# Row-send schedule on the Pool queue moved one tile slot earlier and evened out, with the first step-table work moved forward on the tensor and vector engines

A Trainium2 kernel in raw Bass, reviewed for correctness before it was run.

## The reference

~~~python
import numpy as np
import jax
import jax.numpy as jnp
def _softmax(x, axis=-1):
    return jax.nn.softmax(x, axis=axis)
def _gelu(x):
    return jax.nn.gelu(x, approximate=True)
def _silu(x):
    return jax.nn.silu(x)
def _sigmoid(x):
    return jax.nn.sigmoid(x)
def _layernorm(x, axis=-1, eps=1e-05):
    m = jnp.mean(x, axis=axis, keepdims=True)
    v = jnp.var(x, axis=axis, keepdims=True)
    return (x - m) / jnp.sqrt(v + eps)
def _scatter_add(tgt, idx, src, axis=0):
    return tgt.at[idx].add(src)
def _segment_sum(src, seg, n):
    return jax.ops.segment_sum(src, seg, n)
kernel_name = 'mk_audio_tower_d1_tok_audfeat768_r4_b19ad9'
def setup_inputs(seed: int=0):
    np.random.seed(seed)
    _w = jnp.asarray
    def _rec_inputs():
        import jax
        import jax.numpy as jnp
        _rk = jax.random.key(seed)
        x = -0.000183583 + 0.999963 * jax.random.normal(jax.random.fold_in(_rk, 1), (32, 125, 192), jnp.float32)
        return x
    x = _rec_inputs()
    def _L0_tok_setup():
        import jax, jax.numpy as jnp
        import numpy as np
        KEEP_RATIO = 0.7
        key = jax.random.key(seed)
        kx, kw = jax.random.split(key)
        B, N, D = (32, 1024, 192)
        x = jax.random.normal(kx, (B, N, D), dtype=jnp.float32)
        w = jax.random.normal(kw, (D, 1), dtype=jnp.float32) * (1.0 / np.sqrt(D))
        b = jnp.zeros((1,), dtype=jnp.float32)
        return {'x': x, 'w': w, 'b': b}
    _L0_tok_all = _L0_tok_setup()
    _L0_tok_in = {k: v for k, v in _L0_tok_all.items() if k in ('w', 'b')}
    del _L0_tok_all
    def _L0_attn_setup():
        import jax, jax.numpy as jnp
        import numpy as np
        NUM_HEADS = 12
        S_BITS = 4
        ZP = 128.0
        def fq_act(t, s):
            q = jnp.clip(jnp.round(t / s) + ZP, 0.0, 255.0)
            return (q - ZP) * s
        def fq_weight(w, s):
            sc = s[:, None]
            return jnp.clip(jnp.round(w / sc), -128.0, 127.0) * sc
        def log_int_softmax(x, scale, bits=S_BITS):
            x_int = x / scale
            x_int = x_int - jnp.max(x_int, axis=-1, keepdims=True)
            n = 30.0
            x0_int = jnp.floor(-0.6931 / scale)
            x_int = jnp.maximum(x_int, n * x0_int)
            q = jnp.floor(x_int / x0_int)
            r = x_int - x0_int * q
            c0 = 0.35815147
            b_int = jnp.floor(0.96963238 / c0 / scale)
            c_int = jnp.floor(1.0 / c0 / (scale * scale))
            z = r * (r + b_int) + c_int
            exp_int = jnp.maximum(jnp.floor(z * jnp.exp2(n - q)), 0.0)
            exp_sum = jnp.sum(exp_int, axis=-1, keepdims=True)
            ratio = jnp.round(exp_sum / jnp.maximum(exp_int, 1.0))
            big = jnp.floor(jnp.log2(ratio))
            big = big + jnp.where(ratio - jnp.exp2(big) >= jnp.exp2(big - 1.0), 1.0, 0.0)
            qmax = 2.0 ** bits
            out = jnp.exp2(-jnp.clip(big, 0.0, qmax - 1.0))
            return jnp.where((big >= qmax) | (exp_int == 0.0), 0.0, out)
        key = jax.random.key(seed)
        ks = jax.random.split(key, 5)
        B, N, C = (32, 197, 192)
        x = jax.random.normal(ks[0], (B, N, C), jnp.float32)
        w_qkv = jax.random.normal(ks[1], (3 * C, C), jnp.float32) * 0.02
        b_qkv = jax.random.normal(ks[2], (3 * C,), jnp.float32) * 0.02
        w_proj = jax.random.normal(ks[3], (C, C), jnp.float32) * 0.02
        b_proj = jax.random.normal(ks[4], (C,), jnp.float32) * 0.02
        sw_qkv = jnp.max(jnp.abs(w_qkv), axis=1) / 127.0
        sw_proj = jnp.max(jnp.abs(w_proj), axis=1) / 127.0
        s_a1 = jnp.array([4.4 / 255.0], jnp.float32)
        s_attn = jnp.array([3.0 / 255.0], jnp.float32)
        s_a2 = jnp.array([1.0 / 255.0], jnp.float32)
        s_a3 = jnp.array([0.25 / 255.0], jnp.float32)
        return {'x': x, 'w_qkv': w_qkv, 'b_qkv': b_qkv, 'w_proj': w_proj, 'b_proj': b_proj, 'sw_qkv': sw_qkv, 'sw_proj': sw_proj, 's_a1': s_a1, 's_attn': s_attn, 's_a2': s_a2, 's_a3': s_a3}
    _L0_attn_all = _L0_attn_setup()
    _L0_attn_in = {k: v for k, v in _L0_attn_all.items() if k in ('w_qkv', 'b_qkv', 'w_proj', 'b_proj', 'sw_qkv', 'sw_proj', 's_a1', 's_attn', 's_a2', 's_a3')}
    del _L0_attn_all
    def _L0_ffn_setup():
        import jax, jax.numpy as jnp
        import numpy as np
        B, S, H = (2, 256, 192)
        E, K, I = (16, 4, 192)
        ALPHA, LIMIT, EPS = (1.702, 7.0, 1e-05)
        def _swiglu(h):
            x_glu, x_lin = jnp.split(h, 2, axis=-1)
            x_glu = jnp.minimum(x_glu, LIMIT)
            x_lin = jnp.clip(x_lin, -LIMIT, LIMIT)
            return x_glu * jax.nn.sigmoid(ALPHA * x_glu) * (x_lin + 1.0)
        key = jax.random.key(seed)
        ks = jax.random.split(key, 7)
        x = jax.random.normal(ks[0], (B, S, H), dtype=jnp.float32)
        scale = jnp.ones((H,), jnp.float32)
        gate_w = jax.random.normal(ks[1], (E, H), jnp.float32) * 0.02
        gate_b = jnp.zeros((E,), jnp.float32)
        w1 = jax.random.normal(ks[2], (E, H, 2 * I), jnp.float32) * 0.02
        b1 = jax.random.normal(ks[3], (E, 2 * I), jnp.float32) * 0.02
        w2 = jax.random.normal(ks[4], (E, I, H), jnp.float32) * 0.02
        b2 = jax.random.normal(ks[5], (E, H), jnp.float32) * 0.02
        return {'x': x, 'scale': scale, 'gate_w': gate_w, 'gate_b': gate_b, 'w1': w1, 'b1': b1, 'w2': w2, 'b2': b2}
    _L0_ffn_all = _L0_ffn_setup()
    _L0_ffn_in = {k: v for k, v in _L0_ffn_all.items() if k in ('scale', 'gate_w', 'gate_b', 'w1', 'b1', 'w2', 'b2')}
    del _L0_ffn_all
    return {'x': x, 'L0_tok_w': _L0_tok_in['w'], 'L0_tok_b': _L0_tok_in['b'], 'L0_attn_w_qkv': _L0_attn_in['w_qkv'], 'L0_attn_b_qkv': _L0_attn_in['b_qkv'], 'L0_attn_w_proj': _L0_attn_in['w_proj'], 'L0_attn_b_proj': _L0_attn_in['b_proj'], 'L0_attn_sw_qkv': _L0_attn_in['sw_qkv'], 'L0_attn_sw_proj': _L0_attn_in['sw_proj'], 'L0_attn_s_a1': _L0_attn_in['s_a1'], 'L0_attn_s_attn': _L0_attn_in['s_attn'], 'L0_attn_s_a2': _L0_attn_in['s_a2'], 'L0_attn_s_a3': _L0_attn_in['s_a3'], 'L0_ffn_scale': _L0_ffn_in['scale'], 'L0_ffn_gate_w': _L0_ffn_in['gate_w'], 'L0_ffn_gate_b': _L0_ffn_in['gate_b'], 'L0_ffn_w1': _L0_ffn_in['w1'], 'L0_ffn_b1': _L0_ffn_in['b1'], 'L0_ffn_w2': _L0_ffn_in['w2'], 'L0_ffn_b2': _L0_ffn_in['b2']}
def reference(x, L0_tok_w, L0_tok_b, L0_attn_w_qkv, L0_attn_b_qkv, L0_attn_w_proj, L0_attn_b_proj, L0_attn_sw_qkv, L0_attn_sw_proj, L0_attn_s_a1, L0_attn_s_attn, L0_attn_s_a2, L0_attn_s_a3, L0_ffn_scale, L0_ffn_gate_w, L0_ffn_gate_b, L0_ffn_w1, L0_ffn_b1, L0_ffn_w2, L0_ffn_b2):
    import jax
    import jax.numpy as jnp
    def _L0_tok_ref(x, w, b):
        import jax, jax.numpy as jnp
        import numpy as np
        KEEP_RATIO = 0.7
        scores = jnp.einsum('bnd,do->bn', x, w) + b[0]
        N = x.shape[1]
        k = int(round(N * KEEP_RATIO))
        _, idx = jax.lax.top_k(scores, k)
        return jnp.take_along_axis(x, idx[:, :, None], axis=1)
    def _L0_attn_ref(x, w_qkv, b_qkv, w_proj, b_proj, sw_qkv, sw_proj, s_a1, s_attn, s_a2, s_a3):
        import jax, jax.numpy as jnp
        import numpy as np
        NUM_HEADS = 12
        S_BITS = 4
        ZP = 128.0
        def fq_act(t, s):
            q = jnp.clip(jnp.round(t / s) + ZP, 0.0, 255.0)
            return (q - ZP) * s
        def fq_weight(w, s):
            sc = s[:, None]
            return jnp.clip(jnp.round(w / sc), -128.0, 127.0) * sc
        def log_int_softmax(x, scale, bits=S_BITS):
            x_int = x / scale
            x_int = x_int - jnp.max(x_int, axis=-1, keepdims=True)
            n = 30.0
            x0_int = jnp.floor(-0.6931 / scale)
            x_int = jnp.maximum(x_int, n * x0_int)
            q = jnp.floor(x_int / x0_int)
            r = x_int - x0_int * q
            c0 = 0.35815147
            b_int = jnp.floor(0.96963238 / c0 / scale)
            c_int = jnp.floor(1.0 / c0 / (scale * scale))
            z = r * (r + b_int) + c_int
            exp_int = jnp.maximum(jnp.floor(z * jnp.exp2(n - q)), 0.0)
            exp_sum = jnp.sum(exp_int, axis=-1, keepdims=True)
            ratio = jnp.round(exp_sum / jnp.maximum(exp_int, 1.0))
            big = jnp.floor(jnp.log2(ratio))
            big = big + jnp.where(ratio - jnp.exp2(big) >= jnp.exp2(big - 1.0), 1.0, 0.0)
            qmax = 2.0 ** bits
            out = jnp.exp2(-jnp.clip(big, 0.0, qmax - 1.0))
            return jnp.where((big >= qmax) | (exp_int == 0.0), 0.0, out)
        B, N, C = x.shape
        H = NUM_HEADS
        Dh = C // H
        h = x @ fq_weight(w_qkv, sw_qkv).T + b_qkv
        h = fq_act(h, s_a1)
        qkv = h.reshape(B, N, 3, H, Dh).transpose(2, 0, 3, 1, 4)
        q, k, v = (qkv[0], qkv[1], qkv[2])
        attn = jnp.einsum('bhnd,bhmd->bhnm', q, k) * Dh ** (-0.5)
        attn = fq_act(attn, s_attn)
        attn = log_int_softmax(attn, s_attn)
        o = jnp.einsum('bhnm,bhmd->bhnd', attn, v)
        o = o.transpose(0, 2, 1, 3).reshape(B, N, C)
        o = fq_act(o, s_a2)
        o = o @ fq_weight(w_proj, sw_proj).T + b_proj
        return fq_act(o, s_a3)
    def _L0_ffn_ref(x, scale, gate_w, gate_b, w1, b1, w2, b2):
        import jax, jax.numpy as jnp
        import numpy as np
        B, S, H = (2, 256, 192)
        E, K, I = (16, 4, 192)
        ALPHA, LIMIT, EPS = (1.702, 7.0, 1e-05)
        def _swiglu(h):
            x_glu, x_lin = jnp.split(h, 2, axis=-1)
            x_glu = jnp.minimum(x_glu, LIMIT)
            x_lin = jnp.clip(x_lin, -LIMIT, LIMIT)
            return x_glu * jax.nn.sigmoid(ALPHA * x_glu) * (x_lin + 1.0)
        Bx, Sx, Hx = x.shape
        xf = x.astype(jnp.float32)
        t = xf * jax.lax.rsqrt(jnp.mean(xf * xf, axis=-1, keepdims=True) + EPS) * scale
        t = t.reshape(-1, Hx)
        T = t.shape[0]
        g = t @ gate_w.T + gate_b
        vals, idx = jax.lax.top_k(g, K)
        w = jax.nn.softmax(vals, axis=-1) / K
        full_w = jnp.zeros((T, E), jnp.float32).at[jnp.arange(T)[:, None], idx].set(w)
        h = jnp.einsum('th,ehf->tef', t, w1) + b1
        h = _swiglu(h)
        y = jnp.einsum('tei,eih->teh', h, w2) + b2
        out = jnp.einsum('teh,te->th', y, full_w) * K
        return x + out.astype(x.dtype).reshape(Bx, Sx, Hx)
    h = _L0_tok_ref(x, L0_tok_w, L0_tok_b)
    h = h + _L0_attn_ref(_layernorm(h, axis=-1), L0_attn_w_qkv, L0_attn_b_qkv, L0_attn_w_proj, L0_attn_b_proj, L0_attn_sw_qkv, L0_attn_sw_proj, L0_attn_s_a1, L0_attn_s_attn, L0_attn_s_a2, L0_attn_s_a3)
    h = h + _L0_ffn_ref(_layernorm(h, axis=-1), L0_ffn_scale, L0_ffn_gate_w, L0_ffn_gate_b, L0_ffn_w1, L0_ffn_b1, L0_ffn_w2, L0_ffn_b2)
    return h
_drawn_inputs = setup_inputs
def setup_inputs(seed=0):
    import zlib
    import numpy as np
    out = dict(_drawn_inputs(seed))
    spreads = {'L0_ffn_scale': (1.0, 0.6), 'L0_ffn_gate_b': (0.0, 0.8)}
    factors = {'L0_attn_w_qkv': 5.001,
     'L0_attn_b_qkv': 8.0,
     'L0_attn_w_proj': 4.418,
     'L0_attn_b_proj': 2.914,
     'L0_attn_sw_qkv': 23.631,
     'L0_attn_sw_proj': 57.512,
     'L0_ffn_gate_w': 5.461,
     'L0_ffn_w1': 5.118,
     'L0_ffn_b1': 8.0,
     'L0_ffn_w2': 4.99,
     'L0_ffn_b2': 8.0}
    for name, (base, spread) in spreads.items():
        noise = np.random.default_rng([zlib.crc32(name.encode()), seed]).standard_normal(out[name].shape)
        drawn = base * np.exp(spread * noise) if base else spread * noise
        out[name] = jnp.asarray(drawn.astype(out[name].dtype))
    for name, factor in factors.items():
        out[name] = (out[name] * factor).astype(out[name].dtype)
    return out
~~~

## The kernel before

This version passed the check below.

Parts that the change does not touch are left out, as marked.

~~~python
from contextlib import ExitStack
import numpy as np
import concourse.bass as bass
from concourse import mybir
ALU = mybir.AluOpType
ACT = mybir.ActivationFunctionType
AX = mybir.AxisListType.X
F32 = mybir.dt.float32
F16 = mybir.dt.float16
BF16 = mybir.dt.bfloat16
I8 = mybir.dt.int8
I16 = mybir.dt.int16
I32 = mybir.dt.int32
U16 = mybir.dt.uint16
B, N, C = 32, 125, 192
KEEP = 88
H, DH = 12, 16
E, FF = 16, 192
T = B * KEEP
TT = T // 128
NQ = B // 4
NT = 3 * NQ
MAIN = 96
TAIL = 32
HC = 3
CA, CB = 128, C - 128
STEP = 256
TOPK = 4
REGION = T
NBLK = E * REGION // STEP
ROWS = 128 * NT
FILL = 1024
NFILL = -(-(NBLK + 1) * STEP // FILL)
NS = T * TOPK // STEP + E - 1
UNROLL = 8
HEAD = 16
HEADQ = NQ - 2
assert (HEADQ * 4 * KEEP * TOPK - E * (STEP - 1)) // STEP >= HEAD
ROW = 2 * C + 16
OUTSIDE = 65536
XS = 16.0
WS = 64.0
LN_EPS = 1e-5
C0 = 0.35815147
SPREAD = 112
G7 = 7.0 / (1.0 + float(np.exp(-1.702 * 7.0)))
TINY = 2.0 ** -60
NEG = -3.0e38
POS = 3.0e38
RATIO_M = float(np.float32((4.0 / 3.0) * (1.0 - 2.0 ** -9) * (1.0 + 2.0 ** -20))) * 2.0 ** 112
def audio_tower(nc, x, tok_w, tok_b, w_qkv, b_qkv, w_proj, b_proj, sw_qkv, sw_proj, s_a1, s_attn,
                s_a2, s_a3, ffn_scale, gate_w, gate_b, w1, b1, w2, b2, out):
    ctx = ExitStack()
    with ctx:
        def sb(name, shape, dt):
            return ctx.enter_context(nc.sbuf_tensor(name, shape, dt))
        def pb(name, shape, dt):
            return ctx.enter_context(nc.psum_tensor(name, shape, dt))
        def sem(name):
            return ctx.enter_context(nc.semaphore(name))
        out_rows = out.rearrange("b n c -> (b n) c")
        region = nc.dram_tensor("region", (NFILL * FILL // STEP, STEP, ROW), I16, kind="Internal").ap()
        region_rows = region.rearrange("k p c -> (k p) c")
        y_dram = nc.dram_tensor("expert_rows", (ROWS * TOPK, C), F32, kind="Internal").ap()
# ... lines 65 to 67 left out
        def carve(shape, dt, size):
            count = int(np.prod(shape)) * size
            words = (count + 3) // 4
            view = arena[:, used[0]:used[0] + words].bitcast(dt) if dt != F32 else arena[:, used[0]:used[0] + words]
            used[0] += words
            if len(shape) == 2:
                return view.rearrange("p (a b) -> p a b", a=shape[0])
            if len(shape) == 3:
                return view.rearrange("p (a b c) -> p a b c", a=shape[0], b=shape[1])
            return view
# ... lines 78 to 118 left out
        WA = sb("WA", [128, 768 + C], F16)
        WD = sb("WD", [128, 768 + C], F16)
# ... lines 121 to 253 left out
        y_ps = pX[:, 0:2 * C].rearrange("p (j c) -> p j c", j=2)
        names = """tok_loaded small_loaded pads_zeroed nat_loaded nat8 nat_wide zeroed wt_ps wt_done consts
            iota_ready masks_ready
            scored score_ready diag_ready bcast tied ranked picked gathered evac_x stat_a stat_b var1 root1
            norm1 high1 low1 pool_steps xT_tail xr_filled xr_drained qk_cast bias_rows v_cast
            scores_ready u_ready max_ready w_ready g_ready rho_ready pow_ready sq_ready e_ready
            sum_ready sum1_ready ln_ready y_ready ratio_ready rb_ready p_ready pT_ready pTs_ready o_ready
            o8_ready oq_ready proj_ready pr_a resid stats2
            dve_chain root2 var2 ssq2 base_ready norm2 high2 low2 tT_drained ter_copied coeffs
            spread log_ready root_ready
            stage_scaled bias_scaled stage_high stage_low extra_loaded extra_scaled extra_high extra_low extra_zero
            rows_zeroed route_consts masked gsub_ready exp_ready slots_ready
            counted tabs_spread table_cols tabs_ready own_ready weights_ready
            h_ready hl_ready l_done gs_ready a_ready hi_ready lo_ready lot_ready ave_ready te_copied mm2_done y_out dest_ready
            tails_zeroed rk_done scales_ready summed tile_out combined out_stored""".split()
        s = {n: sem(n) for n in names}
        row_sent = [sem(f"row_sent{i}") for i in range(3)]
        meta_loaded = [sem(f"meta_loaded{i}") for i in range(UNROLL)]
        step_loaded = [sem(f"step_loaded{i}") for i in range(UNROLL)]
        y_sent = [sem(f"y_sent{i}") for i in range(4)]
        y_loaded = [sem(f"y_loaded{i}") for i in range(NQ)]
        x_loaded = [sem(f"x_loaded{i}") for i in range(4)]
        stage_loaded = [sem(f"stage_loaded{i}") for i in range(2)]
        K_UQ, K_X, K_IX, K_GB, K_C, K_NB2, K_KK, K_CO, K_TINY = range(9)
        def k(col):
            return kf[:, col:col + 1]
        def low_halves(eng, pairs, full, done):
            eng.tensor_tensor(pairs[:, :, C:256], full[:, :, CA:C], pairs[:, :, CA:C], ALU.subtract).then_inc(done, 1)
            eng.tensor_tensor(pairs[:, :, 256:384], full[:, :, 0:CA], pairs[:, :, 0:CA], ALU.subtract).then_inc(done, 1)
        LAST = NT + 6
        def quad_at(st, phase):
            q = (st - phase) // 3
            return q if (st - phase) % 3 == 0 and 0 <= q < NQ else None
        COEFFS, NORM, TURN, GATE, RANK, SEND = 5, 6, 7, 7, 8, 9
        TAILQ = NQ - 2
        def fill_order():
            order = []
            for st in range(LAST):
                i, nxt = st % 3, st // 3 + 1 < NQ
                if nxt:
                    order += [(st, "qk", 1)] if i == 1 else [(st, "v", 0)] if i == 2 else [(st, "x", 0), (st, "x", 1)]
                    order += [(st, "qk", 2), (st, "qk", 3)] if i == 1 else []
                if nxt and i != 1:
                    order += [(st, "x", 2)] if i == 0 else [(st, "v", 1)]
                if quad_at(st, RANK) is not None:
                    order += [("rank", quad_at(st, RANK))]
                if quad_at(st, TURN) is not None:
                    order += [("rows", quad_at(st, TURN), m) for m in range(2)]
                if nxt and i == 1:
                    order += [(st, "qk", 4)]
                if quad_at(st, GATE) is not None:
                    order += [("gate", quad_at(st, GATE))]
                if nxt and i < 2:
                    order += [(st, "qk", 5 * i)]
            return {name: 11 + n for n, name in enumerate(order)}
        FILLS = fill_order()
        def fill(*name):
            return FILLS[name]
        def sends(st):
            return SENDS[st]
        SENDS, queue = [], []
        for st in range(LAST):
            if st <= NT and quad_at(st, SEND) is not None:
                queue += [(quad_at(st, SEND), n) for n in range(3 * TOPK)]
            if st > NT and quad_at(st, RANK) is not None and quad_at(st, RANK) < NQ - 1:
                queue += [(quad_at(st, RANK), n) for n in range(3 * TOPK)]
            room = 5 if st == NT else len(queue) if st > NT else (3, 3, 6)[st % 3]
            SENDS.append(queue[:room])
            del queue[:room]
        def tile_slots(eng, slot, count=NT + 3):
            for st in range(count):
                slot(st, st, st // 3)
        def turned(q):
            return rT_ps if q < NQ - 1 else rT_last
        def experts_of(q):
            return expert_ps if q < NQ - 1 else expert_last
        COLUMNS = ((0, FF, 0), (FF + CA, 2 * FF, FF), (FF, FF + CA, 2 * CA))
        def step_slots(eng, slot, between=None):
            for st in range(NS + 7):
                slot(st, st, st // UNROLL)
                if between is not None:
                    between(st)
        LASTQ = NQ - 1
        TURN_AT, GATE_AT, RANK_AT, COUNT_AT, SPREAD_AT, WORDS_AT, WEIGH_AT = 2, 4, 5, 6, 7, HEAD + 1, 20
        ROUTE_CONSTS = 38
        def by_half(full):
            return full.rearrange("p k (n j) -> p k j n", j=2)
        def active(st, lag):
            return lag <= st < NS + lag
        block = ctx.enter_context(nc.Block())
        @block.sync
        def _(sp):
            def small(dst, src):
                sp.dma_start(dst, src, allow_slow_non_contiguous=True).then_inc(s["small_loaded"], 16)
            sp.dma_start(wtok[:, :], tok_w.rearrange("c o -> (o c)").partition_broadcast(N)).then_inc(s["tok_loaded"], 16)
            for g in range(4):
                for lo, hi in ((0, SPREAD), (SPREAD, N)):
                    sp.dma_start(x_in[lo:hi, 8 * g:8 * g + 8, :],
                                 x[8 * g:8 * g + 8, lo:hi].rearrange("b n c -> n b c")).then_inc(x_loaded[g], 16)
            for col, v in enumerate((tok_b, s_a1, s_attn, s_a2, s_a3)):
# ... lines 354 to 399 left out
            for m in range(2, E // 2 + 1):
                for f in range(*((0, 24) if m == 2 else (24, 34) if m == 3 else (34, NFILL) if m == 4 else (0, 0))):
                    fill_rows(f)
                if m < E // 2:
                    sp.wait_ge(s["stage_low"], 12 * (m - 1))
                    load_pair(m % 2, 2 * m)
            def sent(quads):
                for r in range(3):
                    sp.wait_ge(row_sent[r], 16 * 12 * len(range(r, quads, 3)))
            sent(HEADQ)
            sp.wait_ge(s["tabs_ready"], 1)
# ... lines 411 to 449 left out
        def _(pool):
# ... lines 451 to 550 left out
            def cast_qk(st, r, c):
                pool.wait_ge(s["xr_drained"], fill(st if c else st - 1, "qk", c) + 1)
                settled()
                pool.tensor_copy((qT, kT)[c // HC][r][:, c % HC, :], qk8[:, c, :]).then_inc(s["qk_cast"], 1)
            def low_rows(q):
                pool.wait_ge(s["high2"], q + 1)
                low_halves(pool, rows[q % 3], tn, s["low2"])
            def send_row(q, n):
                i, m = n // TOPK, n % TOPK
                pool.wait_ge(s["slots_ready"], q + 1)
                pool.wait_ge(s["low2"], 2 * q + 2)
                pool.indirect_dma_start(region_rows, bass.IndirectOffsetOnAxis(ap=slots[q % 3][:, i, m:m + 1], axis=0),
                                        rows[q % 3][:, i, :].bitcast(I16), None, bounds_check=E * REGION - 1,
                                        oob_is_err=False).then_inc(row_sent[q % 3], 16)
            def cast_v(q, r, h, at):
                pool.wait_ge(s["xr_drained"], at + 1)
                settled()
                for b in range(2):
                    pool.tensor_copy(vq[r][:, 2 * h + b, :, 0:DH],
                                     v8[0:MAIN, 2 * h + b, :].rearrange("p (h d) -> p h d", d=DH)).then_inc(s["v_cast"], 1)
            low_x(0)
            low_x(1)
            def slot(st, n, q):
                i, rn = st % 3, (st // 3 + 1) % 2
                pending = list(sends(st))
                def send(count):
                    for q_, n_ in pending[:count]:
                        send_row(q_, n_)
                    del pending[:count]
                if pending and pending[0] == (0, 0):
                    pool.wait_ge(s["rows_zeroed"], 16 * NFILL + 64)
                if quad_at(st, TURN) is not None and quad_at(st, TURN) < TAILQ:
                    low_rows(quad_at(st, TURN))
                if st <= NT:
                    send((3, 0, 3)[i] if st < NT else 2)
                if 2 <= st <= NT + 1:
                    pool.wait_ge(s["o8_ready"], n - 1)
                    if st >= 3:
                        pool.wait_ge(s["proj_ready"], n - 2)
                    settled()
                    pool.tensor_copy(oq[:, :], o8[:, :]).then_inc(s["oq_ready"], 1)
                if i == 0 and st < NT:
                    low_pair(q, q * 2, st // 3 % 2, st == 0,
                             [sum(q_ % 3 == ring for t in range(st + 1) for q_, _ in sends(t)) for ring in range(3)])
                if st // 3 + 1 < NQ:
                    if i == 1:
                        for c in range(2 * HC):
                            cast_qk(st, rn, c)
                            if 1 <= c <= 3:
                                send(1)
                    if i == 2:
                        send(1)
                        cast_v(q + 1, rn, 0, fill(st, "v", 0))
                        cast_v(q + 1, rn, 1, fill(st, "v", 1))
                        send(1)
                if i == 2 and st // 3 + 2 < NQ:
                    low_x(q + 2)
                send(len(pending))
            tile_slots(pool, slot)
            def send_rows(st, p, it):
                b = (st - 7) % 4
                if active(st, 7):
                    pool.wait_ge(s["y_out"], p - 6)
                    pool.wait_ge(s["dest_ready"], p - 6)
                    settled()
                    for j in range(2):
                        pool.indirect_dma_start(y_dram, bass.IndirectOffsetOnAxis(ap=dest[(st - 7) % 8][:, j:j + 1], axis=0),
                                                ysb[b][:, j, :], None, bounds_check=ROWS * TOPK - 1,
                                                oob_is_err=False).then_inc(y_sent[b], 16)
            def last_quad(st):
                if 7 <= st < 7 + 3 * TOPK // 2:
                    for n in (2 * (st - 7), 2 * (st - 7) + 1):
                        send_row(LASTQ, n)
            step_slots(pool, send_rows, last_quad)
        @block.scalar
        def _(act):
            act.wait_ge(s["zeroed"], 8)
            act.wait_ge(s["nat8"], 8)
            act.activation(w_wide[:, :, 0:C], w_i8, ACT.Copy).then_inc(s["nat_wide"], 1)
            act.activation(w_wide[:, :, C:256], w_i8[:, :, CA:C], ACT.Copy).then_inc(s["nat_wide"], 1)
            for j in range(2):
                act.activation(wp_wide[:, j, :, 0:DH], wp_i8[:, j, :].rearrange("p (h d) -> p h d", d=DH),
                               ACT.Copy).then_inc(s["nat_wide"], 1)
            act.wait_ge(s["wt_ps"], 3)
            for dst, src in ((WA, wT_ps[0]), (WD, wT_ps[1])):
                act.activation(dst[:, 0:768].rearrange("p (g d) -> p g d", d=32)[:, :, 0:DH],
                               src[:, 0:2 * C].rearrange("p (g d) -> p g d", d=DH), ACT.Copy).then_inc(s["wt_done"], 1)
                act.activation(dst[:, 768:768 + C], src[:, 2 * C:3 * C], ACT.Copy).then_inc(s["wt_done"], 1)
# ... lines 639 to 728 left out
            def slot(st, n, q):
# ... lines 730 to 769 left out
                if i == 2 and st // 3 + 2 < NQ:
                    high_x(q + 2)
                if quad_at(st, NORM) is not None:
                    high_rows(quad_at(st, NORM))
                if quad_at(st, TURN) is not None:
                    last_rows(quad_at(st, TURN))
                if nxt and i == 1:
                    quant_qk(q + 1, 4, fill(st, "qk", 4))
                if quad_at(st, COEFFS) is not None:
                    row_log(quad_at(st, COEFFS))
                if st < NT:
                    act.wait_ge(s["e_ready"], n + 1)
# ... lines 782 to 784 left out
                if st < NT:
                    act.wait_ge(s["ln_ready"], n + 1)
                    act.activation(S_sq[:, :, :], S_sq[:, :, :], ACT.Exp, scale=-1.0).then_inc(s["y_ready"], 1)
                if quad_at(st, COEFFS) is not None:
                    row_root(quad_at(st, COEFFS))
                if st == NT - 1:
                    for e in range(TAILQ):
                        exp_gates(e)
                if quad_at(st, RANK) is not None and quad_at(st, RANK) >= TAILQ:
                    exp_gates(quad_at(st, RANK))
            tile_slots(act, slot)
            act.activation(tv[:, 11:12], fs[:, 0:1], ACT.Gelu_apprx_sigmoid)
# ... lines 797 to 857 left out
        def _(dve):
# ... lines 859 to 1038 left out
            def evac_rT(q, m):
                dve.wait_ge(s["xr_filled"], fill("rows", q, m) + 1)
                if q >= 1:
                    dve.wait_ge(s["ter_copied"], q)
                dst = xTr[:, :, 0:256] if m == 0 else xTr[:, :, 256:384]
                dve.tensor_copy(dst, turned(q)[m]).then_inc(s["xr_drained"], 1)
                if m == 1:
# ... lines 1046 to 1107 left out
            def slot(st, n, q):
# ... lines 1109 to 1131 left out
                    dve.wait_ge(s["sum1_ready"], n)
                    if st >= 2:
                        dve.wait_ge(s["rb_ready"], n - 1)
                    dve.tensor_tensor(S_ratio[:, :, :], S_sq[:, :, :], esum1[:, :].unsqueeze(2).broadcast_to([128, H, KEEP]),
                                      ALU.mult).then_inc(s["ratio_ready"], 1)
                    dve.wait_ge(s["ratio_ready"], n)
                    if st >= 2:
                        dve.wait_ge(s["p_ready"], n - 1)
                    dve.tensor_scalar(S_rb[:, :, :], S_ratio[:, :, :], RATIO_M, None, ALU.mult).then_inc(s["rb_ready"], 1)
                    dve.wait_ge(s["rb_ready"], n)
                    if st >= 2:
                        dve.wait_ge(s["pT_ready"], 2 * n - 2)
                    dve.tensor_scalar(S_p[:, :, :], S_rb[:, :, :].bitcast(I16), -1, 0x7F80, ALU.bitwise_xor,
                                      ALU.bitwise_and).then_inc(s["p_ready"], 1)
                if nxt and i == 0:
                    evac_xT(1, fill(st, "x", 1))
                if st < NT:
                    dve.wait_ge(s["g_ready"], n + 1)
                    dve.wait_ge(s["sq_ready"], n)
                    dve.scalar_tensor_tensor(S_rho[:, :, :], S_g[:, :, :], k(K_X), S_w[:, :, :], ALU.mult,
                                             ALU.subtract).then_inc(s["rho_ready"], 1)
                    dve.wait_ge(s["e_ready"], n)
                    dve.tensor_scalar(S_pow[:, :, :], S_g[:, :, :], 127.0, 128.0, ALU.add, ALU.mult).then_inc(s["pow_ready"], 1)
                if nxt and i == 0:
                    evac_xT(2, fill(st, "x", 2))
                if nxt and i == 2:
                    quant_v(q + 1, 1, fill(st, "v", 1))
                if quad_at(st, NORM) is not None:
                    norm_rows(quad_at(st, NORM))
                if 3 <= st < NT + 3:
                    dve.wait_ge(s["pr_a"], n - 2)
                    dve.scalar_tensor_tensor(xsel[:, m, :], pr8[:, :], sc[:, 4:5], xsel[:, m, :], ALU.mult,
                                             ALU.add).then_inc(s["resid"], 1)
                if quad_at(st, TURN) is not None:
                    evac_rT(quad_at(st, TURN), 0)
                if i == 2 and st // 3 + 2 < NQ:
                    norm_x(q + 2)
                if 3 <= st < NT + 3:
                    dve.wait_ge(s["resid"], n - 2)
                    dve.bn_stats(stb[:, m, :], xsel[:, m, :]).then_inc(s["stats2"], 1)
                if quad_at(st, TURN) is not None:
                    evac_rT(quad_at(st, TURN), 1)
                if quad_at(st, COEFFS) is not None:
                    row_coeffs(quad_at(st, COEFFS))
                if quad_at(st, RANK) is not None:
                    find_slots(quad_at(st, RANK))
                if quad_at(st, NORM) is not None and quad_at(st, NORM) >= TAILQ:
                    low_tail(quad_at(st, NORM))
                if st < NT:
                    dve.wait_ge(s["sq_ready"], n + 1)
                    dve.wait_ge(s["pow_ready"], n + 1)
                    dve.wait_ge(s["ln_ready"], n)
                    dve.wait_ge(s["sum_ready"], n)
                    dve.scalar_tensor_tensor(S_e[:, :, :], S_sq[:, :, :], k(K_KK), S_pow[:, :, :].bitcast(BF16), ALU.add,
                                             ALU.mult).then_inc(s["e_ready"], 1)
                    dve.wait_ge(s["e_ready"], n + 1)
                    dve.wait_ge(s["sum1_ready"], n)
                    dve.tensor_reduce(esum[:, :], S_e[:, :, :], AX, ALU.add).then_inc(s["sum_ready"], 1)
                    dve.wait_ge(s["sum_ready"], n + 1)
                    dve.wait_ge(s["ratio_ready"], n)
                    dve.tensor_scalar(esum1[:, :], esum[:, :], 1.0, None, ALU.max).then_inc(s["sum1_ready"], 1)
                if quad_at(st, GATE) is not None:
                    top_experts(quad_at(st, GATE))
                if st == NT:
                    step_blocks(0)
                if st == NT + 1:
                    step_table(0)
            def step_blocks(late):
                if not late:
                    for u in range(4):
                        dve.memset(digits[:, u:u + 1], 16.0 ** u)
                    dve.memset(taken[:, :], 0.0)
                    for t in ends:
                        dve.memset(t[:, 0:E], 0.0)
                dve.wait_ge(s["counted"], late + 1)
                link(dve.tensor_tensor(cnt[:, :], cnt_ps[late], ebase[:, :], ALU.subtract))
                link(dve.tensor_scalar(nbi[:, 0, :], cnt[:, :], float((STEP - 1) * late), None, ALU.add))
                link(dve.tensor_scalar(nbi[:, 1, :], nbi[:, 0, :], 8, None, ALU.logical_shift_right))
                if late:
                    link(dve.tensor_copy(cnt[:, :], nbi[:, 1, :]))
                    dve.tensor_tensor(ends[0][:, E:], cnt[:, :], taken[:, 0:E], ALU.subtract)
                    link(dve.tensor_tensor(nbf[:, :], cnt[:, :], taken[:, 1:E + 1], ALU.subtract))
                else:
                    dve.tensor_copy(ends[0][:, E:], nbi[:, 1, :])
                    link(dve.tensor_copy(nbf[:, :], nbi[:, 1, :]))
                for m in range(4):
                    a, b = ends[m % 2], ends[1 - m % 2]
                    link(dve.tensor_tensor(b[:, E:], a[:, E:], a[:, E - 2 ** m:2 * E - 2 ** m], ALU.add))
                end = ends[0][:, E:]
                p0 = pcol[:, 0:1]
                dve.scalar_tensor_tensor(ejunk[:, 0, :], end, p0, ones_e[:, :], ALU.is_le, ALU.mult, accum_out=tv[:, 0:1])
                link(dve.scalar_tensor_tensor(ejunk[:, 1, :], end, p0, nbf[:, :], ALU.is_le, ALU.mult, accum_out=tv[:, 1:2]))
                if late:
                    link(dve.scalar_tensor_tensor(tv[:, 3:4], p0, tv[:, 1:2], taken[:, 0:1], ALU.subtract, ALU.add))
                else:
                    link(dve.tensor_tensor(tv[:, 3:4], p0, tv[:, 1:2], ALU.subtract))
                link(dve.tensor_scalar(tv[:, 4:5], tv[:, 0:1], float(E - 1), None, ALU.min))
                link(dve.scalar_tensor_tensor(tv[:, 5:6], tv[:, 0:1], float(REGION // STEP), tv[:, 3:4], ALU.mult, ALU.add))
                link(dve.tensor_scalar(tv[:, 5:6], tv[:, 5:6], float(NBLK), None, ALU.min))
                for v in range(2):
                    ins = dve.tensor_scalar(tdiag[:, v, :], idh[:, 0:64], tv[:, 4 + v:5 + v], None, ALU.mult)
                ins.then_inc(s["table_cols"], 1)
                if not late:
# ... lines 1235 to 1237 left out
                    link(dve.tensor_tensor(taken[:, 0:E], ejunk[:, 1, :], ejunk[:, 0, :], ALU.subtract))
            def step_table(late):
                first, count = HEAD * late, (HEAD, 48)[late]
                a, b = first // 8, (first + count) // 8
# ... lines 1242 to 1262 left out
            def last_quad(st):
# ... lines 1264 to 1272 left out
                if st == SPREAD_AT:
                    step_table(1)
                if WEIGH_AT <= st < WEIGH_AT + NQ:
                    order_experts(st - WEIGH_AT)
# ... lines 1277 to 1324 left out
            for q in range(NQ):
                for m in range(TOPK):
                    for i in range(2):
                        n = 3 * q + i
                        if m == 0:
                            dve.wait_ge(y_loaded[q], 48)
                            dve.wait_ge(s["base_ready"], 2 * q + i + 1)
                        else:
                            dve.wait_ge(s["combined"], TOPK * 2 * q + 2 * m - 1 + i)
                        dve.scalar_tensor_tensor(xsel[:, n, :], ybuf[n][:, C * m:C * m + C], W4[:, n, m:m + 1], xsel[:, n, :],
                                                 ALU.mult, ALU.add).then_inc(s["combined"], 1)
        @block.tensor
        def _(pe):
# ... lines 1338 to 1435 left out
                                                     (xTr[:, 2, cols], 2), (tEr[:, cols], 3))):
                        ins = pe.matmul(experts_of(q)[:, i, :], lhs, gws[:, kind, :], start=n == 0, stop=n == 4)
                ins.then_inc(s["xr_filled"], 1)
            def rank_rows(q):
                def times(n):
                    return masks[:, n:n + 1, :].broadcast_to([128, 3, E])
                pe.wait_ge(s["masked"], q + 1)
                pe.wait_ge(s["xr_drained"], fill("rank", q))
                dst = experts_of(q)
                pe.matmul(dst, ones_h[:, :], first_slot[:, :].unsqueeze(1).broadcast_to([128, 3, E]), start=True, stop=False)
                for n in range(3 * q):
                    pe.matmul(dst, ones_h[:, :], times(n), start=False, stop=False)
                for i in range(3):
                    for m in range(i):
                        pe.matmul(dst[:, i, :], ones_h[:, :], masks[:, 3 * q + m, :], start=False, stop=False)
                    ins = pe.matmul(dst[:, i, :], lowi[:, :], masks[:, 3 * q + i, :], start=False, stop=i == 2)
                ins.then_inc(s["xr_filled"], 1)
            def count_rows(late):
                quads = NQ if late else HEADQ
                pe.wait_ge(s["masked"], quads)
                if late:
                    pe.wait_ge(s["xr_drained"], 11 + len(FILLS))
                else:
                    pe.wait_ge(s["u_ready"], NT)
                pe.matmul(cnt_ps[late], ones_h[:, :], first_slot[:, :], start=True, stop=False)
                for n in range(3 * quads):
                    ins = pe.matmul(cnt_ps[late], ones_h[:, :], masks[:, n, :], start=False, stop=n == 3 * quads - 1)
                ins.then_inc(s["counted"], 1)
            def spread_table(late):
                pe.wait_ge(s["table_cols"], late + 1)
                pe.matmul(tab_ps[late], ones_h[:, :], tdiag[:, :, :], start=True, stop=True).then_inc(s["tabs_spread"], 1)
            def slot(st, n, q):
                i, nxt = st % 3, st // 3 + 1 < NQ
                if nxt and i == 1:
                    project_qk(q + 1, 1, fill(st, "qk", 1))
                if nxt and i == 2:
                    project_v(q + 1, 0, fill(st, "v", 0))
                if st < NT - 1:
                    Q = q if (st + 1) % 3 else q + 1
                    scores(n + 1, Q, (st + 1) % 3, ((st + 1) // 3) % 2)
                if nxt and i == 0:
                    pe.wait_ge(s["low1"], 2 * (q + 1) + 2)
                    transpose_x(0, fill(st, "x", 0))
                    transpose_x(1, fill(st, "x", 1))
                if nxt and i == 1:
                    project_qk(q + 1, 2, fill(st, "qk", 2))
                    project_qk(q + 1, 3, fill(st, "qk", 3))
                if 1 <= st <= NT:
                    pe.wait_ge(s["p_ready"], n)
                    if st >= 2:
                        pe.wait_ge(s["pTs_ready"], 2 * n - 2)
                    for h in range(8):
                        ins = pe.transpose(pP[0:KEEP, 0, 128 * h:128 * h + 128], S_p[:, h, :].bitcast(BF16), idb[:, :])
                    ins.then_inc(s["pT_ready"], 1)
                    if st >= 3:
                        pe.wait_ge(s["pr_a"], n - 2)
                    for h in range(8, 12):
                        ins = pe.transpose(pP[0:KEEP, 1, 128 * (h - 8):128 * (h - 8) + 128], S_p[:, h, :].bitcast(BF16),
                                           idb[:, :])
                    ins.then_inc(s["pT_ready"], 1)
                if nxt and i == 0:
                    transpose_x(2, fill(st, "x", 2))
                if nxt and i == 2:
                    project_v(q + 1, 1, fill(st, "v", 1))
                if quad_at(st, RANK) is not None:
                    rank_rows(quad_at(st, RANK))
                if quad_at(st, TURN) is not None:
                    for m in range(2):
                        turn_rows(quad_at(st, TURN), m)
                if nxt and i == 1:
                    project_qk(q + 1, 4, fill(st, "qk", 4))
                if 2 <= st <= NT + 1:
                    pe.wait_ge(s["oq_ready"], n - 1)
                    if st >= 3:
                        pe.wait_ge(s["pr_a"], n - 2)
                    pe.wait_ge(s["pTs_ready"], 2 * n if st <= NT else 2 * NT)
                    for c in range(HC):
                        pe.matmul(proj_ps, oq[:, 128 * c:128 * c + 128], WpT[:, c, :], start=c == 0, stop=False)
                    ins = pe.matmul(proj_ps, one_of[:, :].broadcast_to([128, 128]), p_rows[:, :], start=False, stop=True)
                    ins.then_inc(s["proj_ready"], 1)
                if 1 <= st <= NT:
                    ip, rp = (st - 1) % 3, ((st - 1) // 3) % 2
                    pe.wait_ge(s["pTs_ready"], 2 * n)
                    qp = q if st % 3 else q - 1
                    pe.wait_ge(s["v_cast"], 4 * qp + 4)
                    if st >= 2:
                        pe.wait_ge(s["o8_ready"], n - 1)
                    for c in range(HC):
                        for j in range(4):
                            for b, lo, hi in ((ip, 0, MAIN), (3, MAIN, 128)):
                                ins = pe.matmul(pO[32 * j:32 * j + 32, 128 * c + lo:128 * c + hi],
                                                vq[rp][0:KEEP, b, 4 * c + j, :], pTs[0:KEEP, 3 * j + c, lo:hi],
                                                start=True, stop=True)
                    ins.then_inc(s["o_ready"], 1)
                if st == NT:
                    count_rows(0)
                if st == NT + 1:
                    spread_table(0)
                if quad_at(st, GATE) is not None:
                    gate_rows(quad_at(st, GATE))
                if nxt and i < 2:
                    project_qk(q + 1, 5 * i, fill(st, "qk", 5 * i))
            tile_slots(pe, slot)
            pe.wait_ge(s["o8_ready"], NT)
            pe.wait_ge(s["pr_a"], NT)
            pe.wait_ge(s["own_ready"], 1)
            pe.wait_ge(s["tabs_ready"], 2)
            pe.wait_ge(s["stage_low"], 12 * E // 2)
            words = []
            def load_words(a, b):
                _, more = nc.values_load_multi_w_load_instructions(
                    packw[0:1, 1 + a:1 + b], [mybir.EngineType.PE],
                    skip_runtime_bounds_check_because="each of the eight fields of four bits is cut out before it is used")
                words.extend(more)
            load_words(0, HEAD // 8)
            def expert(n):
                return (words[n // 8] >> (4 * (n % 8))) & (E - 1)
            def last_quad(st):
                for m in range(2):
                    if st == TURN_AT + m:
                        turn_rows(LASTQ, m)
                if st == GATE_AT:
                    gate_rows(LASTQ)
                if st == RANK_AT:
                    rank_rows(LASTQ)
                if st == COUNT_AT:
                    count_rows(1)
                if st == SPREAD_AT:
                    spread_table(1)
                if st == WORDS_AT:
                    pe.wait_ge(s["tabs_ready"], 4)
                    load_words(HEAD // 8, 8)
            def products(st, p, it):
                r, u = st % 2, st % UNROLL
                if active(st, 2):
# ... lines 1571 to 1578 left out
                    for window, dst in enumerate((hidG[r], hidC[r], hidL[r])):
                        for n, (kind, rhs) in enumerate(((0, x3[:, 0, :]), (0, x3[:, 2, :]), (1, x3[:, 0, :]),
                                                         (2, x3[:, 1, :]), (3, tail[:, :]))):
                            ins = pe.matmul(dst, w1s[:, kind, bass.ds(k_, 1), 128 * window:128 * window + 128].rearrange("p o f -> p (o f)"),
                                            rhs, start=n == 0, stop=n == 4)
                        ins.then_inc(s["hl_ready" if dst is hidL[r] else "h_ready"], 1)
                if active(st, 5):
                    g = (st - 5) % 4
# ... lines 1587 to 1613 left out
_INS = ['x', 'L0_tok_w', 'L0_tok_b', 'L0_attn_w_qkv', 'L0_attn_b_qkv', 'L0_attn_w_proj', 'L0_attn_b_proj',
        'L0_attn_sw_qkv', 'L0_attn_sw_proj', 'L0_attn_s_a1', 'L0_attn_s_attn', 'L0_attn_s_a2', 'L0_attn_s_a3',
        'L0_ffn_scale', 'L0_ffn_gate_w', 'L0_ffn_gate_b', 'L0_ffn_w1', 'L0_ffn_b1', 'L0_ffn_w2', 'L0_ffn_b2']
_OUTS = [((B, KEEP, C), 'float32')]
def kernel(**inputs):
# ... lines 1619 to 1624 left out
    for name in _INS:
        a = _np.ascontiguousarray(inputs[name])
        arrays[f"in_{name}_dram"] = a
        args.append(nc.dram_tensor(f"in_{name}_dram", a.shape, _mybir.dt.from_np(a.dtype), kind="ExternalInput").ap())
    for i, (shape, dtype) in enumerate(_OUTS):
        dt = _mybir.dt.from_np(_np.dtype(dtype))
        args.append(nc.dram_tensor(f"out_{i}_dram", shape, dt, kind="ExternalOutput").ap())
    audio_tower(nc, *args)
    r = _run(nc, [arrays], core_ids=[0])
    got = tuple(r.results[0][f"out_{i}_dram"] for i in range(len(_OUTS)))
    return got[0]
~~~

## The change

The change starts sending a quad's routed rows in the slot that ranks them (`SEND` goes from 9 to 8). It spreads the twelve indirect sends as four per slot instead of three, three and six. The sends in the third slot of each quad go behind that slot's casts, so the value casts are not held up. In slot `NT + 1`, `spread_table(0)` and `step_table(0)` move to an earlier place, so that the step words for the expert phase are ready sooner.

~~~diff
--- before.py
+++ after.py
@@ -283,9 +283,9 @@
         LAST = NT + 6
         def quad_at(st, phase):
             q = (st - phase) // 3
             return q if (st - phase) % 3 == 0 and 0 <= q < NQ else None
-        COEFFS, NORM, TURN, GATE, RANK, SEND = 5, 6, 7, 7, 8, 9
+        COEFFS, NORM, TURN, GATE, RANK, SEND = 5, 6, 7, 7, 8, 8
         TAILQ = NQ - 2
         def fill_order():
             order = []
             for st in range(LAST):
@@ -316,9 +316,9 @@
             if st <= NT and quad_at(st, SEND) is not None:
                 queue += [(quad_at(st, SEND), n) for n in range(3 * TOPK)]
             if st > NT and quad_at(st, RANK) is not None and quad_at(st, RANK) < NQ - 1:
                 queue += [(quad_at(st, RANK), n) for n in range(3 * TOPK)]
-            room = 5 if st == NT else len(queue) if st > NT else (3, 3, 6)[st % 3]
+            room = 5 if st == NT else len(queue) if st > NT else (4, 4, 4)[st % 3]
             SENDS.append(queue[:room])
             del queue[:room]
         def tile_slots(eng, slot, count=NT + 3):
             for st in range(count):
@@ -581,9 +581,9 @@
                     pool.wait_ge(s["rows_zeroed"], 16 * NFILL + 64)
                 if quad_at(st, TURN) is not None and quad_at(st, TURN) < TAILQ:
                     low_rows(quad_at(st, TURN))
                 if st <= NT:
-                    send((3, 0, 3)[i] if st < NT else 2)
+                    send((3, 0, 0)[i] if st < NT else 2)
                 if 2 <= st <= NT + 1:
                     pool.wait_ge(s["o8_ready"], n - 1)
                     if st >= 3:
                         pool.wait_ge(s["proj_ready"], n - 2)
@@ -598,12 +598,10 @@
                             cast_qk(st, rn, c)
                             if 1 <= c <= 3:
                                 send(1)
                     if i == 2:
-                        send(1)
                         cast_v(q + 1, rn, 0, fill(st, "v", 0))
                         cast_v(q + 1, rn, 1, fill(st, "v", 1))
-                        send(1)
                 if i == 2 and st // 3 + 2 < NQ:
                     low_x(q + 2)
                 send(len(pending))
             tile_slots(pool, slot)
@@ -1161,8 +1159,10 @@
                 if 3 <= st < NT + 3:
                     dve.wait_ge(s["pr_a"], n - 2)
                     dve.scalar_tensor_tensor(xsel[:, m, :], pr8[:, :], sc[:, 4:5], xsel[:, m, :], ALU.mult,
                                              ALU.add).then_inc(s["resid"], 1)
+                if st == NT + 1:
+                    step_table(0)
                 if quad_at(st, TURN) is not None:
                     evac_rT(quad_at(st, TURN), 0)
                 if i == 2 and st // 3 + 2 < NQ:
                     norm_x(q + 2)
@@ -1193,10 +1193,8 @@
                 if quad_at(st, GATE) is not None:
                     top_experts(quad_at(st, GATE))
                 if st == NT:
                     step_blocks(0)
-                if st == NT + 1:
-                    step_table(0)
             def step_blocks(late):
                 if not late:
                     for u in range(4):
                         dve.memset(digits[:, u:u + 1], 16.0 ** u)
@@ -1465,8 +1463,10 @@
                 pe.wait_ge(s["table_cols"], late + 1)
                 pe.matmul(tab_ps[late], ones_h[:, :], tdiag[:, :, :], start=True, stop=True).then_inc(s["tabs_spread"], 1)
             def slot(st, n, q):
                 i, nxt = st % 3, st // 3 + 1 < NQ
+                if st == NT + 1:
+                    spread_table(0)
                 if nxt and i == 1:
                     project_qk(q + 1, 1, fill(st, "qk", 1))
                 if nxt and i == 2:
                     project_v(q + 1, 0, fill(st, "v", 0))
@@ -1528,10 +1528,8 @@
                                                 start=True, stop=True)
                     ins.then_inc(s["o_ready"], 1)
                 if st == NT:
                     count_rows(0)
-                if st == NT + 1:
-                    spread_table(0)
                 if quad_at(st, GATE) is not None:
                     gate_rows(quad_at(st, GATE))
                 if nxt and i < 2:
                     project_qk(q + 1, 5 * i, fill(st, "qk", 5 * i))
~~~

## The check

The check is the build for the chip, then a run in the instruction-level simulator with its race detector on. The run must end, and the outputs must be finite and agree with the reference within bounds. The ways it can end:

A. it passes
B. a data race: two accesses to the same memory (SBUF, PSUM or DRAM) that nothing orders, a PSUM bank conflict among them
C. a semaphore race: a wait that different increments can meet, or an increment or clear that is not ordered with a wait and can change what the wait sees
D. deadlock or hang: instructions wait on each other for ever, whether the build finds the cycle, the simulator stops, or the run times out
E. NaN or inf turns up in an output or on the way
F. wrong values: finite, but they differ from the reference by more than the check allows
G. a read of memory that was never written or still holds another tile's data, or an access out of bounds
H. the build refuses the kernel: no space, an operand or instruction that the hardware rules do not allow, or a check of the builder such as low-precision accumulation
I. the chip stops the program with an error

## The review, before the run

Constants: NQ = 8, NT = 24, `tile_slots` runs st 0..26, and each quad has 3·TOPK = 12 sends.

**Send list.** With SEND = 8, quads 0..5 enter the queue at st = 8, 11, 14, 17, 20, 23. Quad 6 enters at st = 26 through the RANK branch. Room of 4 drains each of quads 0..4 in three slots. Quad 5 goes 4 at st 23, 5 at st 24 and 3 at st 25. No send is lost or doubled, so the total that `sent(HEADQ)` waits for, 16·24 per ring, is still reached if the queue runs to its end.

**Sends in the ranking slot.** At st = 8 Pool sends nothing early, since `(3, 0, 0)[2]` is 0. It does the `oq` copy, both `cast_v` calls and `low_x`, and only then `send(len(pending))`, which waits `slots_ready >= 1`. That comes from DVE's `find_slots(0)` in slot 8, fed by `rank_rows(0)`. All Pool results that PE shows needing in slot 8 (`oq_ready`, `v_cast`) precede the sends. No cycle is visible here. `low2 >= 2` was met by `low_rows(0)` in slot 7.

**rows_zeroed.** The wait moves to the start of slot 8. The last fills follow `stage_low >= 24`, which two pairs of twelve supply from Pool slots 0 and 3. Safe as far as shown.

**Row and slot rings.** Quad 0 finishes sending in slot 10. `high_rows(3)` comes at slot 15 and `find_slots(3)` at slot 17, so reuse has more slack than before.

**Table move.** `spread_table(0)` at the head of PE slot 25 waits `table_cols >= 1`, from DVE's `step_blocks(0)` at the end of slot 24. That needs `counted` from PE slot 24. DVE's `step_table(0)` in slot 25 then needs only the head of PE slot 25. No cycle. The placement of `tab_ps[0]` is hidden. `count_rows(0)` waits `u_ready >= NT`, which suggests the score banks, idle by then. A conflict with `proj_ps` or `pP` cannot be excluded from the text, but is unlikely.

**Least trusted place: the Pool slot with i == 0.** `low_pair` is called between the early sends and the final `send(len(pending))`. It receives `[sum(q_ % 3 == ring for t in range(st + 1) for q_, _ in sends(t)) for ring in range(3)]`. This is one count per `row_sent` ring, and it includes everything scheduled for the current slot.

Before the change, room at i == 0 was 3 and `send((3, 0, 3)[i])` issued all 3, so the count equalled the sends already issued. Now room is 4 while `send((3, 0, 0)[i] if st < NT else 2)` still issues 3. The fourth goes out only in `send(len(pending))`, after `low_pair`.

At st = 9:
- `SENDS[8]` holds 4 sends and `SENDS[9]` holds 4, so the list is [8, 0, 0].
- Issued before `low_pair` are 4 + 3 = 7.
- Each send adds 16 on completion, so `row_sent[0]` can reach only 112. A wait for 16·8 = 128 needs the eighth send, which stands later in the same in-order Pool queue.

The body of `low_pair` is not shown. A per-ring total inclusive of this slot, lined up with the three `row_sent` semaphores, reads as a wait that all sends issued so far have landed. With such a wait Pool stops in slot 9. The next `oq_ready`, `qk_cast` and `stage_low` never come, and PE, DVE, ACT and SP stop behind it. The same mismatch recurs at st = 12, 15, 18 and 21.

If `low_pair` used the list some other way, the rest of the change looks sound.

**Numerics and layouts.** Unchanged: the same instructions run on the same operands.

A 0.14, B 0.03, C 0.02, D 0.77, E 0.01, F 0.01, G 0.01, H 0.01, I 0.00.

Forecast: D

## The result

The version deadlocked.

~~~text
DeadlockException: Deadlock detected!
simulate(): machine quiescent with 9 timeline(s) still parked — deadlock:
  core 0 I-1681: parked on SemWait { wait: SyncWait { sync_type: semaphore, id: 215, ant_name: Some("row_sent0"), wait_mode: sem_ge_imm, wait_value: Some(128), wait_reg: None }, receive_overhead_ns: 35 }
  core 0 I-1683: parked on DeviceAcquire { device: Engine { engine: Pool, component: WAIT_STAGE }, role: OTHER, parts: DeviceParts { mask: 65535, mode: 0 } }
  core 0 I-1685: parked on DeviceAcquire { device: Engine { engine: Pool, component: WAIT_STAGE }, role: OTHER, parts: DeviceParts { mask: 65535, mode: 0 } }
  core 0 I-1687: parked on DeviceAcquire { device: Engine { engine: Pool, component: WAIT_STAGE }, role: OTHER, parts: DeviceParts { mask: 65535, mode: 0 } }
  core 0 I-1690: parked on DeviceAcquire { device: Engine { engine: Pool, component: WAIT_STAGE }, role: OTHER, parts: DeviceParts { mask: 65535, mode: 0 } }
  core 0 I-197: parked on SemWait { wait: SyncWait { sync_type: semaphore, id: 177, ant_name: Some("stage_low"), wait_mode: sem_ge_imm, wait_value: Some(48), wait_reg: None }, receive_overhead_ns: 0 }
  core 0 I-3376: parked on SemWait { wait: SyncWait { sync_type: semaphore, id: 168, ant_name: Some("tT_drained"), wait_mode: sem_ge_imm, wait_value: Some(4), wait_reg: None }, receive_overhead_ns: 4 }
  core 0 I-5803: parked on SemWait { wait: SyncWait { sync_type: semaphore, id: 130, ant_name: Some("xr_filled"), wait_mode: sem_ge_imm, wait_value: Some(56), wait_reg: None }, receive_overhead_ns: 11 }
  core 0 I-9344: parked on SemWait { wait: SyncWait { sync_type: semaphore, id: 167, ant_name: Some("low2"), wait_mode: sem_ge_imm, wait_value: Some(4), wait_reg: None }, receive_overhead_ns: 12 }
  Core 0: PL waits for an instruction of its own.
  Core 0: PL is stuck at I-1681 (TensorTensor, kernel.py:490): row_sent0 (Sem215) is 112 and must be >= 128. PL I-1693 (DMACopy, kernel.py:562) would add 16, but comes 6 instructions after this wait, on the same engine; 28 more instructions would add to it.
  Core 0: ACT is stuck at I-3376 (EventSemaphore, just before kernel.py:707): tT_drained (Sem168) is 2 and must be >= 4. DVE I-5811 (EventSemaphore, just before kernel.py:1185) would add 2, but comes 5 instructions after I-5803, where DVE is stuck; 6 more instructions would add to it.
  Core 0: PE is stuck at I-9344 (EventSemaphore, just before kernel.py:1422): low2 (Sem167) is 2 and must be >= 4. PL I-1695 (TensorTensor, kernel.py:281) would add 1, but comes 7 instructions after I-1681, where PL is stuck; 13 more instructions would add to it.
[cut]
~~~

## The repair

A later version passed the same check. Against the failing version:

~~~diff
--- before.py
+++ after.py
@@ -311,19 +311,19 @@
             return FILLS[name]
         def sends(st):
             return SENDS[st]
         SENDS, queue = [], []
         for st in range(LAST):
             if st <= NT and quad_at(st, SEND) is not None:
                 queue += [(quad_at(st, SEND), n) for n in range(3 * TOPK)]
             if st > NT and quad_at(st, RANK) is not None and quad_at(st, RANK) < NQ - 1:
                 queue += [(quad_at(st, RANK), n) for n in range(3 * TOPK)]
-            room = 5 if st == NT else len(queue) if st > NT else (4, 4, 4)[st % 3]
+            room = 5 if st == NT else len(queue) if st > NT else (3, 4, 5)[st % 3]
             SENDS.append(queue[:room])
             del queue[:room]
         def tile_slots(eng, slot, count=NT + 3):
             for st in range(count):
                 slot(st, st, st // 3)
         def turned(q):
             return rT_ps if q < NQ - 1 else rT_last
         def experts_of(q):
             return expert_ps if q < NQ - 1 else expert_last
~~~

## Why

**The lines.** Three lines have to agree, one in the schedule and two in Pool's slot. The schedule gives slots with `i == 0` their room: `(4, 4, 4)[st % 3]`. The early sends issue only three of those four: `send((3, 0, 0)[i] if st < NT else 2)`. Then `low_pair` is called with `[sum(q_ % 3 == ring for t in range(st + 1) for q_, _ in sends(t)) for ring in range(3)]`, which counts every send scheduled up to and including the current slot. The fourth send is issued only by `send(len(pending))`, after `low_pair`, in the same instruction stream.

**The arithmetic.**
- With `SEND` at 8, quad 0 enters the queue at st = 8. `SENDS[8]` and `SENDS[9]` hold four sends each, all of ring 0.
- In slot 8 all four go out by the trailing `send(len(pending))`.
- In slot 9 three go out early, which makes seven. Each adds 16 on completion, so `row_sent0` reaches 112.
- `low_pair` at st = 9 gets 8 for ring 0, and 16·8 = 128.

The tool reports this: "row_sent0 (Sem215) is 112 and must be >= 128".

In code order the waiter, I-1681, comes first. The holder, I-1693, a DMACopy at kernel.py:562 (the `indirect_dma_start` of `send_row`), "comes 6 instructions after this wait, on the same engine". Pool therefore waits for an instruction of its own that it has not reached.

**The rest of the stop.**
- Pool's slot 10 would run `low_rows(1)`, which lifts `low2` from 2 to 4. PE waits for that 4.
- DVE waits for `xr_filled` 56. Counting `fill_order` from 11 gives `fill("rows", 1, 0)` = 55, so this is `evac_rT(1, 0)` in slot 10, which PE must feed.
- ACT waits for `tT_drained`, which DVE would raise five instructions after its own stop.
- A wait for `stage_low` at 48 is also parked. It matches SP's `12 * (m - 1)` at m = 5, and those increments appear to come from `low_pair`, whose fourth call, in slot 9, would complete four pairs of twelve; its body is left out.

**The version before.** Room was 3 at `i == 0` and the early sends issued 3. The count therefore equalled what had already been issued.

**The repair.** `(3, 4, 5)[st % 3]` makes the room at `i == 0` equal to the three early sends again. At st = 9 the list says 5 + 3 = 8, and all eight are issued before `low_pair`. The sum stays twelve per quad, so no send is lost. This cures the order; the wait itself is left as it was.

Everything else in the change stands in the passing version: `SEND` at 8, `(3, 0, 0)[i]`, the two `send(1)` calls removed around `cast_v`, and the earlier `spread_table(0)` and `step_table(0)`. With the repaired room, none of these fails the check. Keeping `(4, 4, 4)` and issuing four sends early with `(4, 0, 0)[i]` would fit the same count; not run.

**Not settled.** The body of `low_pair` is left out. That I-1681 at kernel.py:490 belongs to it follows from the value 128, from the line lying in Pool's omitted part, and from the passing repair. Why `low_pair` must wait for row sends is not shown.

## On a chip

The chip should hang as well: the eighth increment belongs to a DMA that Pool issues only after the wait, and the Trainium skill's page "PSUM — Partial Sum Buffer" calls the GpSimd queue strict FIFO. Its page "Debugging Trainium Hangs" lists unsatisfiable semaphore waits as a usual cause of kernel hangs. No run on a chip is shown.

## The review in hindsight

The review was right. The deciding step was to set the room of each slot against what `send((3, 0, 0)[i] if st < NT else 2)` issues before `low_pair`, and to notice that the sum over `range(st + 1)` includes the current slot. It worked this out at st = 9 to 112 against 128 on `row_sent[0]`, and the tool printed exactly those values. It also said openly that the body of `low_pair` was hidden and that the wait was inferred from its argument.

One detail of the aftermath was incomplete. The review wrote "The next `oq_ready`, `qk_cast` and `stage_low` never come, and PE, DVE, ACT and SP stop behind it." This holds for what follows the stop (the `oq` copy of slot 9 stands before `low_pair` and still runs), but the semaphore that stops PE first, `low2`, is not named. PE went on to slot 10 and stopped on `low2 >= 4`, which `low_rows(1)` in Pool's slot 10 would have supplied. `quad_at(10, TURN)` gives 1, so Pool's side of this could have been counted from the code; PE's wait for `low2` lies in a part left out. It does not alter the forecast.

## What to carry to other kernels

When a schedule table is rebalanced, find every place that derives a semaphore target from that table, and compare the target with the increments issued before the wait in the same engine's stream, trip by trip. Where that engine's sends alone raise the semaphore, a wait for a count that includes the current trip can be met only if all of that trip's counted sends stand before the wait. A correct total per quad or per loop does not show this, because an engine that waits for its own later instruction stops with the totals still right.
